# A change to a kernel

A Trainium2 kernel in raw Bass. Each change is traced through the code before it is run; then its result is given, and at the end why.

## The inputs

From the reference program:

~~~python
kernel_name = 'mk_adaln_d1_jaxref_r8_7c14a1'
~~~

The reference program's inputs, by name, type and shape:

~~~text
L0_attn_x: float32 [8, 512, 128]
L0_attn_A: float32 [64, 64]
L0_attn_Bw: float32 [64, 128]
L0_attn_Bb: float32 [64]
L0_attn_Cw: float32 [128, 64]
L0_attn_Cb: float32 [128]
L0_attn_Dw: float32 [128, 128]
L0_attn_Db: float32 [128]
L0_attn_W_ih: float32 [384, 128]
L0_attn_b_ih: float32 [384]
L0_attn_W_hh: float32 [384, 128]
L0_attn_b_hh: float32 [384]
L0_attn_proj_w: float32 [128, 128]
L0_attn_proj_b: float32 [128]
L0_attn_gate_w: float32 [2, 128]
L0_attn_gate_b: float32 [2]
L0_ffn_gate_w: float32 [8, 128]
L0_ffn_w1: float32 [8, 128, 512]
L0_ffn_b1: float32 [8, 512]
L0_ffn_w2: float32 [8, 512, 128]
L0_ffn_b2: float32 [8, 128]
L0_c: float32 [8, 128]
L0_wmod: float32 [128, 768]
~~~

## The kernel

This version passes the check below.

~~~python
import concourse.bass as bass
from concourse import mybir
from contextlib import ExitStack
F32 = mybir.dt.float32
BF16 = mybir.dt.bfloat16
ALU = mybir.AluOpType
ACT = mybir.ActivationFunctionType
AX = mybir.AxisListType
P = 128
B = 8
T = 16
NT = 32
SSM = 64
E = 8
FC = 4
EPS = 1e-5
ZS_COLS = 2 * B
BANK = 512
WIDE = 96
KB = 3
W_HH, W_IH, W_B, W_DG = 0, 3 * P, 6 * P, 7 * P
W_PROJ = W_DG + P + 2
W_ROUTE = W_PROJ + P
W_MOD = W_ROUTE + E
W_ALL = W_MOD + 6 * P
BI_OUT = 0
BI_B2 = BI_OUT + 2 * P + 2
BI_ALL = BI_B2 + E * P
CB_N, CB_IH, CB_HH = 0, 2, 5
CB_ALL = 8
C_ID, C_SCORE = 0, P
C_ALL = C_SCORE + E
Y_S, Y_G, Y_R = 0, P, P + 2
FFN0 = 10
SEED_STEPS = 6
BIAS_STEPS = 9
LOOP_FIRST, LOOP_TURNS = 4, 13
def adaln_kernel(nc, x, silu_in, weights, ssm_weights, w1, b1, w2, col_bias, bias_a, bias_b,
                 bias_const, const, out):
    ctx = ExitStack()
    with ctx:
        def sb(name, shape, dt=F32):
            return ctx.enter_context(nc.sbuf_tensor(name, shape, dt))
        def bank(name):
            return ctx.enter_context(nc.psum_tensor(name, [P, 512], F32))
        def sem(name):
            return ctx.enter_context(nc.semaphore(name))
        x_sb = sb("x_sb", [P, NT * P])
        w_sb = sb("w_sb", [P, W_ALL])
        ws_sb = sb("ws_sb", [SSM, SSM + P])
        w1_sb = sb("w1_sb", [P, E * FC * P])
        w2_sb = sb("w2_sb", [P, E * FC * P])
        b1_sb = sb("b1_sb", [P, E * FC])
        cb_sb = sb("cb_sb", [P, CB_ALL])
        gate_bias = sb("gate_bias", [P, 3])
        r_seed = sb("r_seed", [P, P])
        n_seed = sb("n_seed", [P, 2 * P])
        zs_seed = sb("zs_seed", [P, T * ZS_COLS])
        const_sb = sb("const_sb", [P, C_ALL])
        ba_sb = sb("ba_sb", [KB, BI_ALL])
        bb_sb = sb("bb_sb", [KB, BI_ALL])
        bc_sb = sb("bc_sb", [KB, KB])
        part_f = sb("part_f", [KB, BI_ALL])
        part_b = sb("part_b", [KB, BI_ALL], BF16)
        bias_bf = sb("bias_bf", [KB, BI_ALL], BF16)
        ones_bf = sb("ones_bf", [KB, P], BF16)
        ct_sb = sb("ct_sb", [P, B])
        ct_sig = sb("ct_sig", [P, B])
        ct_tok = sb("ct_tok", [P, P])
        mod = sb("mod", [P, 6 * P])
        mod_a = sb("mod_a", [P, 2 * P])
        mod_s = sb("mod_s", [P, 2 * P])
        h_hist = sb("h_hist", [P, 2, P])
        h_scan = sb("h_scan", [P, 2, 3 * WIDE])
        zeros = sb("zeros", [P, P])
        s_hist = sb("s_hist", [SSM, 2, P])
        r_fac = sb("r_fac", [P, 2, B, 2])
        z_fac = sb("z_fac", [P, 2, 2, B, 3])
        nhn = sb("nhn", [P, 2, B, 3])
        eps = sb("eps", [P, 1])
        half = sb("half", [P, 1])
        st1 = sb("st1", [P, 6])
        ve1 = sb("ve1", [P, 1])
        ve2 = sb("ve2", [P, 1])
        mv1 = sb("mv1", [P, 2])
        rs1 = sb("rs1", [P, 1])
        xn1 = sb("xn1", [P, P])
        xc1 = sb("xc1", [P, P])
        h1 = sb("h1", [P, P])
        h1T = sb("h1T", [P, 2, P])
        g_sb = sb("g_sb", [P, 2])
        yr_sb = sb("yr_sb", [P, P])
        mix = sb("mix", [P, P])
        mixg = sb("mixg", [P, P])
        x1_sb = sb("x1_sb", [P, 2, P])
        st2 = sb("st2", [P, 6])
        mv2 = sb("mv2", [P, 2])
        rs2 = sb("rs2", [P, 1])
        xn2 = sb("xn2", [P, P])
        xc2 = sb("xc2", [P, P])
        h2 = sb("h2", [P, P])
        h2T = sb("h2T", [P, 2, P])
        lmax = sb("lmax", [P, 1])
        ld = sb("ld", [P, E])
        sp = sb("sp", [P, E])
        sn = sb("sn", [P, E])
        rn = sb("rn", [P, E])
        ex = sb("ex", [P, E])
        esum = sb("esum", [P, 1])
        prob = sb("prob", [P, 1])
        score = sb("score", [P, E])
        top = sb("top", [P, 1])
        sel = sb("sel", [P, 2, E])
        hid_a = sb("hid_a", [P, 2, P])
        hid_b = sb("hid_b", [P, 2, P])
        acc = sb("acc", [P, 2, P])
        accg = sb("accg", [P, P])
        o_sb = sb("o_sb", [P, 2, P])
        nr_bank = [bank("nr_bank0"), bank("nr_bank1")]
        zs_bank = bank("zs_bank")
        hid_bank = [bank("hid_bank_a"), bank("hid_bank_b")]
        y_bank = [bank("y_bank0"), bank("y_bank1")]
        work = bank("work")
        c_loaded, s_loaded, m_loaded = sem("c_loaded"), sem("s_loaded"), sem("m_loaded")
        x0_loaded, w_loaded, x_loaded = sem("x0_loaded"), sem("w_loaded"), sem("x_loaded")
        w1_loaded, w2_loaded = sem("w1_loaded"), sem("w2_loaded")
        bias_step, ones_set = sem("bias_step"), sem("ones_set")
        ct_sig_done, ct_done, ct_ready = sem("ct_sig_done"), sem("ct_done"), sem("ct_ready")
        mod_filled, mod_copied, mod_step, mod_ready = (
            sem("mod_filled"), sem("mod_copied"), sem("mod_step"), sem("mod_ready"))
        state_zeroed, half_set, hist_ready = sem("state_zeroed"), sem("half_set"), sem("hist_ready")
        r_ready, z_ready, hn_ready = sem("r_ready"), sem("z_ready"), sem("hn_ready")
        sigr_ready, sig_ready = sem("sigr_ready"), sem("sig_ready")
        r_seeded, n_seeded, zs_seeded, seed_step = sem("r_seeded"), sem("n_seeded"), sem("zs_seeded"), sem("seed_step")
        pre_n_ready, hs_ready, tanh_ready, h_ready = (
            sem("pre_n_ready"), sem("hs_ready"), sem("tanh_ready"), sem("h_ready"))
        ve1_done, ve2_done, rs1_ready, rs2_ready = sem("ve1_done"), sem("ve2_done"), sem("rs1_ready"), sem("rs2_ready")
        ln1_step, ln1_ready, h1_step, h1_ready = sem("ln1_step"), sem("ln1_ready"), sem("h1_step"), sem("h1_ready")
        h1T_filled, h1T_ready = sem("h1T_filled"), sem("h1T_ready")
        y_filled, gates_ready, yr_ready, mix_ready = (
            sem("y_filled"), sem("gates_ready"), sem("yr_ready"), sem("mix_ready"))
        mixg_done, x1_ready, ln2_step, ln2_ready = sem("mixg_done"), sem("x1_ready"), sem("ln2_step"), sem("ln2_ready")
        h2_step, h2_ready, h2T_filled, h2T_ready = sem("h2_step"), sem("h2_ready"), sem("h2T_filled"), sem("h2T_ready")
        logits_filled, lmax_done, ld_ready, sp_ready = (
            sem("logits_filled"), sem("lmax_done"), sem("ld_ready"), sem("sp_ready"))
        route_step, prob_done, sel_ready = sem("route_step"), sem("prob_done"), sem("sel_ready")
        w1a_ready, w1b_ready, relu_a_ready, relu_b_ready = (
            sem("w1a_ready"), sem("w1b_ready"), sem("relu_a_ready"), sem("relu_b_ready"))
        w2_done, acc_done, accg_done, o_ready, stored = (
            sem("w2_done"), sem("acc_done"), sem("accg_done"), sem("o_ready"),
            [sem("stored0"), sem("stored1")])
        def ge(eng, s, n):
            if not isinstance(n, int) or n > 0:
                eng.wait_ge(s, n)
        def exists(tile):
            return not isinstance(tile, int) or 0 <= tile < NT
        def slots(eng, slot):
            for c in range(LOOP_FIRST):
                slot(c, c % 2, c // 2)
            with eng.Fori(0, LOOP_TURNS) as i:
                for q in range(2):
                    slot(i * 2 + (LOOP_FIRST + q), q, i + LOOP_FIRST // 2)
            for c in range(LOOP_FIRST + 2 * LOOP_TURNS, NT + 2):
                slot(c, c % 2, c // 2)
        def ffn_steps(c, q, t, lag):
            n = t - FFN0 - lag
            back = 0
            while n < 0:
                n += T
                back += 1
            return c - 1 - back, (q + 1 + back) % 2, n
        def tail(c, t):
            return isinstance(c, int) and c >= NT and (c, t) != (NT, 0)
        def hidden(block_b, c, t, s):
            banks = nr_bank if tail(c, t) and s % 2 else hid_bank
            return banks[block_b][:, 0:P]
        def prev(q, t):
            return (q, (t - 1) * B) if t else (1 - q, (T - 1) * B)
        def r_cols(q, t, width=B):
            return nr_bank[1 - q][:, 2 * P + t * B:2 * P + t * B + width]
        def n_pairs(q, t, width=B):
            return nr_bank[q][:, 2 * t * B:2 * (t * B + width)].rearrange("p (b k) -> p b k", k=2)
        def h_now(k, width=B):
            return h_scan[:, k, 0:3 * width].rearrange("p (b m) -> p b m", m=3)[:, :, 2]
        def z_cols(q, t, width=B):
            at = (q * T + t) * ZS_COLS
            return slice(at, min(at + width, BANK))
        def s_cols(q, t):
            at = (q * T + t) * ZS_COLS + B
            return slice(at, at + B)
        def zs_half(q):
            return zs_bank[:, q * T * ZS_COLS:(q + 1) * T * ZS_COLS]
        mod_sa, mod_ca, mod_ga, mod_sb, mod_cb, mod_gb = (mod[:, k * P:(k + 1) * P] for k in range(6))
        ident = const_sb[:, C_ID:C_ID + P]
        ones_tok = ones_bf[:, :]
        block = ctx.enter_context(nc.Block())
        @block.sync
        def _(eng):
            eng.dma_start(ct_sb[:, :], silu_in[:, :]).then_inc(c_loaded, 16)
            eng.dma_start(x_sb[:, 0:P], x[:, 0:P]).then_inc(x0_loaded, 16)
            eng.dma_start(const_sb[:, :], const[:, :]).then_inc(s_loaded, 16)
            eng.dma_start(ws_sb[:, :], ssm_weights[:, :]).then_inc(s_loaded, 16)
            eng.dma_start(cb_sb[:, :], col_bias[:, :]).then_inc(s_loaded, 16)
            eng.dma_start(b1_sb[:, :], b1[:, :]).then_inc(s_loaded, 16)
            eng.dma_start(x_sb[:, P:], x[:, P:]).then_inc(x_loaded, 16)
            eng.dma_start(w1_sb[:, :], w1[:, :]).then_inc(w1_loaded, 16)
            eng.dma_start(w2_sb[:, :], w2[:, :]).then_inc(w2_loaded, 16)
            def slot(c, q, pair):
                j = c - 2
                if exists(j):
                    ge(eng, o_ready, j + 1)
                    if isinstance(j, int):
                        dst = out[:, j * P:(j + 1) * P]
                    else:
                        dst = out[:, bass.ds(j * P, P)]
                    eng.dma_start(dst, o_sb[:, q, :]).then_inc(stored[q], 16)
            slots(eng, slot)
            for q in range(2):
                eng.wait_ge(stored[q], 16 * NT // 2)
        @block.gpsimd
        def _(eng):
            eng.memset(h_scan[:, :, :], 0.0).then_inc(state_zeroed, 1)
            eng.memset(nhn[:, :, :, :], 0.0).then_inc(state_zeroed, 1)
            eng.memset(r_fac[:, :, :, 0], 0.0).then_inc(state_zeroed, 1)
            eng.memset(z_fac[:, :, 0, :, 0], 0.0).then_inc(state_zeroed, 1)
            eng.memset(z_fac[:, :, 0, :, 1], -1.0).then_inc(state_zeroed, 1)
            eng.memset(s_hist[:, 1, (T - 1) * B:], 0.0).then_inc(state_zeroed, 1)
            eng.memset(zeros[:, :], 0.0).then_inc(half_set, 1)
            eng.memset(half[:, :], -0.5).then_inc(half_set, 1)
            eng.memset(eps[:, :], EPS).then_inc(half_set, 1)
            eng.wait_ge(half_set, 3)
            def rstd(j, mv, ve, rs, step, ve_done, rs_ready):
                ge(eng, step, 2 * j + 2)
                nc.gpsimd.tensor_tensor(ve[:, :], mv[:, 1:2], eps[:, :], ALU.add).then_inc(ve_done, 1)
                ge(eng, ve_done, j + 1)
                nc.gpsimd.tensor_tensor(rs[:, :], ve[:, :], half[:, :], ALU.pow).then_inc(rs_ready, 1)
            def pre_rstd(j):
                rstd(j, mv1, ve1, rs1, ln1_step, ve1_done, rs1_ready)
            def pre_modulate(j):
                ge(eng, ln1_ready, j + 1)
                ge(eng, h1T_filled, j)
                nc.gpsimd.tensor_tensor(xc1[:, :], xn1[:, :], mod_ca, ALU.mult).then_inc(h1_step, 1)
                ge(eng, h1_step, j + 1)
                nc.gpsimd.tensor_tensor(h1[:, :], xc1[:, :], mod_sa, ALU.add).then_inc(h1_ready, 1)
            def slot(c, q, pair):
                if exists(c + 1):
                    pre_rstd(c + 1)
                j = c - 1
                if exists(j):
                    ge(eng, mix_ready, j + 1)
                    nc.gpsimd.tensor_tensor(mixg[:, :], mix[:, :], mod_ga, ALU.mult).then_inc(mixg_done, 1)
                    ge(eng, mixg_done, j + 1)
                    xs = x_sb[:, j * P:(j + 1) * P] if isinstance(j, int) else x_sb[:, bass.ds(j * P, P)]
                    nc.gpsimd.tensor_tensor(x1_sb[:, 1 - q, :], mixg[:, :], xs, ALU.add).then_inc(x1_ready, 1)
                if exists(c + 1):
                    pre_modulate(c + 1)
                if exists(j):
                    rstd(j, mv2, ve2, rs2, ln2_step, ve2_done, rs2_ready)
                    ge(eng, ln2_ready, j + 1)
                    nc.gpsimd.tensor_tensor(xc2[:, :], xn2[:, :], mod_cb, ALU.mult).then_inc(h2_step, 1)
                    ge(eng, h2_step, j + 1)
                    nc.gpsimd.tensor_tensor(h2[:, :], xc2[:, :], mod_sb, ALU.add).then_inc(h2_ready, 1)
                j = c - 2
                if exists(j):
                    ge(eng, acc_done, E * (j + 1))
                    ge(eng, o_ready, j)
                    nc.gpsimd.tensor_tensor(accg[:, :], acc[:, q, :], mod_gb, ALU.mult).then_inc(accg_done, 1)
                    ge(eng, accg_done, j + 1)
                    ge(eng, stored[q], pair * 16 - 16)
                    nc.gpsimd.tensor_tensor(o_sb[:, q, :], accg[:, :], x1_sb[:, q, :], ALU.add).then_inc(o_ready, 1)
            pre_rstd(0)
            eng.wait_ge(mod_ready, 1)
            pre_modulate(0)
            slots(eng, slot)
        @block.scalar
        def _(eng):
            eng.dma_start(w_sb[:, W_MOD:], weights[:, W_MOD:]).then_inc(m_loaded, 16)
            eng.dma_start(ba_sb[:, :], bias_a[:, :]).then_inc(w_loaded, 16)
            eng.dma_start(bb_sb[:, :], bias_b[:, :]).then_inc(w_loaded, 16)
            eng.dma_start(bc_sb[:, :], bias_const[:, :]).then_inc(w_loaded, 16)
            eng.dma_start(w_sb[:, 0:W_MOD], weights[:, 0:W_MOD]).then_inc(w_loaded, 16)
            eng.wait_ge(c_loaded, 16)
            nc.scalar.activation(ct_sig[:, :], ct_sb[:, :], ACT.Sigmoid).then_inc(ct_sig_done, 1)
            for k in range(2):
                eng.wait_ge(mod_filled, k + 1)
                nc.scalar.copy(mod[:, k * 3 * P:(k + 1) * 3 * P],
                               nr_bank[k][:, 0:3 * P]).then_inc(mod_copied, 1)
            def pre_transposed(j, q):
                ge(eng, h1T_filled, j + 1)
                nc.scalar.copy(h1T[:, q, :], work[:, 0:P]).then_inc(h1T_ready, 1)
            def seed_r(q):
                nc.scalar.copy(r_cols(q, 0, P), r_seed[:, :]).then_inc(r_seeded, 1)
            def slot(c, q, pair):
                for t in range(T):
                    g = c * T + t
                    if exists(c):
                        ge(eng, r_ready, g + 1)
                        nc.scalar.activation(r_fac[:, t % 2, :, 1], r_cols(q, t),
                                             ACT.Sigmoid).then_inc(sigr_ready, 1)
                        ge(eng, z_ready, g + 1)
                        nc.scalar.activation(z_fac[:, t % 2, :, :, 2],
                                             zs_bank[:, z_cols(q, t, ZS_COLS)].rearrange("p (g b) -> p g b", b=B),
                                             ACT.Sigmoid).then_inc(sig_ready, 1)
                        ge(eng, pre_n_ready, g + 1)
                        nc.scalar.activation(nhn[:, t % 2, :, 0:3:2],
                                             n_pairs(q, t)[:, :, 1:2].to_broadcast([P, B, 2]),
                                             ACT.Tanh).then_inc(tanh_ready, 1)
                        if t == 3 and exists(c + 1):
                            seed_r(1 - q)
                    j, jq, s = ffn_steps(c, q, t, 0)
                    if exists(j):
                        ge(eng, w1a_ready, j * T + s + 1)
                        u = s // 2 * FC + s % 2 * 2
                        nc.scalar.activation(hid_a[:, s % 2, :], hidden(0, c, t, s), ACT.Relu,
                                             bias=b1_sb[:, u:u + 1]).then_inc(relu_a_ready, 1)
                    if exists(c + 1):
                        if t == 7:
                            pre_transposed(c + 1, 1 - q)
                    j = c - 1
                    if exists(j):
                        if t == 2:
                            ge(eng, y_filled, j + 1)
                            nc.scalar.activation(g_sb[:, :], work[:, Y_G:Y_G + 2], ACT.Sigmoid).then_inc(gates_ready, 1)
                            ge(eng, gates_ready, j + 1)
                            nc.scalar.activation(yr_sb[:, :], work[:, Y_R:Y_R + P], ACT.Copy,
                                                 scale=g_sb[:, 1:2]).then_inc(yr_ready, 1)
                        if t == 9:
                            ge(eng, h2T_filled, j + 1)
                            nc.scalar.copy(h2T[:, 1 - q, :], work[:, 0:P]).then_inc(h2T_ready, 1)
                        if t == 12:
                            ge(eng, ld_ready, j + 1)
                            ge(eng, sel_ready, j)
                            nc.scalar.activation(sp[:, :], ld[:, :], ACT.Sigmoid).then_inc(sp_ready, 1)
                            nc.scalar.activation(sn[:, :], ld[:, :], ACT.Sigmoid, scale=-1.0).then_inc(sp_ready, 1)
            eng.wait_ge(seed_step, SEED_STEPS)
            eng.wait_ge(mod_copied, 2)
            seed_r(0)
            pre_transposed(0, 0)
            slots(eng, slot)
        @block.vector
        def _(eng):
            eng.wait_ge(ct_sig_done, 1)
            nc.vector.tensor_tensor(ct_sig[:, :], ct_sig[:, :], ct_sb[:, :], ALU.mult).then_inc(ct_done, 1)
            eng.wait_ge(ct_done, 1)
            nc.vector.tensor_copy(ct_tok[:, :].rearrange("p (t b) -> p t b", b=B),
                                  ct_sig[:, :].unsqueeze(1).to_broadcast([P, T, B])).then_inc(ct_ready, 1)
            def layer_norm(j, xs, st, mv, rs, xn, step, rs_ready, ready, part):
                if part == 0:
                    nc.vector.bn_stats(st[:, :], xs).then_inc(step, 1)
                if part == 1:
                    if isinstance(j, int):
                        ge(eng, step, 2 * j + 1)
                    nc.vector.bn_aggr(mv[:, :], st[:, :]).then_inc(step, 1)
                if part == 2:
                    ge(eng, rs_ready, j + 1)
                    nc.vector.tensor_scalar(xn[:, :], xs, mv[:, 0:1], rs[:, 0:1],
                                            ALU.subtract, ALU.mult).then_inc(ready, 1)
            def pre(j, part):
                xs = x_sb[:, j * P:(j + 1) * P] if isinstance(j, int) else x_sb[:, bass.ds(j * P, P)]
                if part == 2:
                    ge(eng, h1_step, j)
                layer_norm(j, xs, st1, mv1, rs1, xn1, ln1_step, rs1_ready, ln1_ready, part)
            eng.wait_ge(x0_loaded, 16)
            for part in range(3):
                pre(0, part)
            eng.wait_ge(mod_copied, 2)
            pair = mod[:, :].rearrange("p (s k n) -> p s k n", k=3, n=P)
            ma = mod_a[:, :].rearrange("p (s n) -> p s n", n=P)
            ms = mod_s[:, :].rearrange("p (s n) -> p s n", n=P)
            nc.vector.tensor_scalar(pair[:, :, 1, :], pair[:, :, 1, :], 1.0, None, ALU.add).then_inc(mod_step, 1)
            nc.vector.tensor_scalar(ms, pair[:, :, 2, :], 0.0, 2.0, ALU.is_ge, ALU.mult).then_inc(mod_step, 1)
            nc.vector.scalar_tensor_tensor(out=ma, in0=pair[:, :, 2, :], scalar=-1.0, in1=pair[:, :, 2, :],
                                           op0=ALU.mult, op1=ALU.max).then_inc(mod_step, 1)
            eng.wait_ge(mod_step, 3)
            nc.vector.tensor_scalar(ma, ma, 0.25, None, ALU.max).then_inc(mod_step, 1)
            eng.wait_ge(mod_step, 4)
            nc.vector.scalar_tensor_tensor(out=pair[:, :, 2, :], in0=ms, scalar=-1.0, in1=ma,
                                           op0=ALU.add, op1=ALU.mult).then_inc(mod_ready, 1)
            eng.wait_ge(s_loaded, 64)
            eng.wait_ge(half_set, 3)
            nc.vector.tensor_tensor(gate_bias[:, :], cb_sb[:, CB_IH:CB_IH + 3], cb_sb[:, CB_HH:CB_HH + 3],
                                    ALU.add).then_inc(seed_step, 1)
            eng.wait_ge(seed_step, 1)
            nc.vector.tensor_scalar(r_seed[:, :], zeros[:, :], gate_bias[:, 0:1], None, ALU.add).then_inc(seed_step, 1)
            seed_v = zs_seed[:, :].rearrange("p (t g b) -> p t g b", g=2, b=B)
            zero_v = zeros[:, :].rearrange("p (t b) -> p t b", b=B)
            seed_n = n_seed[:, :].rearrange("p (c k) -> p c k", k=2)
            for g in range(2):
                nc.vector.tensor_scalar(seed_v[:, :, g, :], zero_v, gate_bias[:, 1 + g:2 + g], None,
                                        ALU.add).then_inc(seed_step, 1)
                nc.vector.tensor_scalar(seed_n[:, :, g], zeros[:, :], cb_sb[:, CB_N + g:CB_N + g + 1], None,
                                        ALU.add).then_inc(seed_step, 1)
            eng.wait_ge(seed_step, SEED_STEPS)
            eng.wait_ge(mod_copied, 2)
            def seed_zs(q, part):
                half = slice(part * P, (part + 1) * P)
                nc.vector.tensor_copy(zs_half(q)[:, half], zs_seed[:, half]).then_inc(zs_seeded, 1)
            def seed_n_part(q, part):
                half = slice(part * P, (part + 1) * P)
                nc.vector.tensor_copy(nr_bank[q][:, half], n_seed[:, half]).then_inc(n_seeded, 1)
            seed_n_part(0, 0)
            seed_n_part(0, 1)
            eng.wait_ge(mod_filled, 3)
            seed_zs(0, 0)
            seed_zs(0, 1)
            nc.vector.memset(ones_bf[:, :], 1.0).then_inc(ones_set, 1)
            eng.wait_ge(w_loaded, 64)
            n = 0
            def step(ins):
                nonlocal n
                n += 1
                ins.then_inc(bias_step, 1)
                eng.wait_ge(bias_step, n)
            step(nc.vector.tensor_tensor(part_f[:, :], ba_sb[:, :], bb_sb[:, :], ALU.add))
            for k in range(3):
                mask = bc_sb[:, k:k + 1]
                step(nc.vector.tensor_copy(part_b[:, :], part_f[:, :]))
                if k == 0:
                    step(nc.vector.tensor_scalar(bias_bf[:, :], part_b[:, :], mask, None, ALU.mult))
                else:
                    step(nc.vector.scalar_tensor_tensor(out=bias_bf[:, :], in0=part_b[:, :], scalar=mask,
                                                        in1=bias_bf[:, :], op0=ALU.mult, op1=ALU.add))
                if k < 2:
                    step(nc.vector.tensor_tensor(part_f[:, :], part_f[:, :], part_b[:, :], ALU.subtract))
            eng.wait_ge(x_loaded, 16)
            eng.wait_ge(state_zeroed, 6)
            def route(j, jq, t):
                if t == 10:
                    ge(eng, logits_filled, j + 1)
                    nc.vector.reduce_max(lmax[:, :], work[:, 0:E], AX.X).then_inc(lmax_done, 1)
                if t == 11:
                    ge(eng, lmax_done, j + 1)
                    nc.vector.tensor_scalar(ld[:, :], work[:, 0:E], lmax[:, 0:1], None,
                                            ALU.subtract).then_inc(ld_ready, 1)
                    ge(eng, ld_ready, j + 1)
                    nc.vector.scalar_tensor_tensor(out=score[:, :], in0=ld[:, :], scalar=0.0,
                                                   in1=const_sb[:, C_SCORE:C_SCORE + E],
                                                   op0=ALU.is_ge, op1=ALU.mult).then_inc(route_step, 1)
                if t == 12:
                    ge(eng, route_step, 5 * j + 1)
                    nc.vector.reduce_max(top[:, :], score[:, :], AX.X).then_inc(route_step, 1)
                    ge(eng, sp_ready, 2 * j + 2)
                    nc.vector.reciprocal(rn[:, :], sn[:, :]).then_inc(route_step, 1)
                if t == 13:
                    ge(eng, route_step, 5 * j + 3)
                    nc.vector.tensor_tensor(ex[:, :], sp[:, :], rn[:, :], ALU.mult).then_inc(route_step, 1)
                    ge(eng, route_step, 5 * j + 4)
                    nc.vector.reduce_sum(esum[:, :], ex[:, :], AX.X).then_inc(route_step, 1)
                    ge(eng, route_step, 5 * j + 5)
                    nc.vector.reciprocal(prob[:, :], esum[:, :]).then_inc(prob_done, 1)
                if t == 14:
                    ge(eng, prob_done, j + 1)
                    nc.vector.tensor_scalar(sel[:, jq, :], score[:, :], top[:, 0:1], prob[:, 0:1],
                                            ALU.is_equal, ALU.mult).then_inc(sel_ready, 1)
            def slot(c, q, pair):
                for t in range(T):
                    g = c * T + t
                    pq, pc = prev(q, t)
                    k = t % 2
                    cols = slice(t * B, (t + 1) * B)
                    if exists(c) and (c, t) != (0, 0) if isinstance(c, int) else True:
                        ge(eng, h_ready, g)
                        nc.vector.tensor_copy(nhn[:, k, :, 1], h_now(1 - k))
                    if exists(c):
                        ge(eng, sigr_ready, g + 1)
                        ge(eng, hn_ready, g + 1)
                        pairs = nr_bank[q][:, 2 * t * B:2 * (t + 1) * B]
                        nc.vector.tensor_tensor_scan(pairs, r_fac[:, k, :, :].rearrange("p b k -> p (b k)"), pairs,
                                                     0.0, ALU.mult, ALU.add).then_inc(pre_n_ready, 1)
                    if not isinstance(c, int) or 0 < g <= NT * T:
                        if isinstance(c, int):
                            ge(eng, h_ready, g)
                        nc.vector.tensor_copy(h_hist[:, pq, pc:pc + B], h_now(1 - k)).then_inc(hist_ready, 1)
                    if exists(c):
                        if t in (1, 2) and exists(c + 1):
                            seed_n_part(1 - q, t - 1)
                        ge(eng, sig_ready, g + 1)
                        nc.vector.tensor_tensor(s_hist[:, q, cols], zs_bank[0:SSM, s_cols(q, t)],
                                                z_fac[0:SSM, k, 1, :, 2], ALU.mult).then_inc(hs_ready, 1)
                        if t in (4, 5) and exists(c + 1):
                            seed_zs(1 - q, t - 4)
                        ge(eng, tanh_ready, g + 1)
                        nc.vector.tensor_tensor_scan(h_scan[:, k, 0:3 * B],
                                                     z_fac[:, k, 0, :, :].rearrange("p b m -> p (b m)"),
                                                     nhn[:, k, :, :].rearrange("p b m -> p (b m)"),
                                                     0.0, ALU.mult, ALU.add).then_inc(h_ready, 1)
                    if exists(c - 1) and t == 14:
                        route(c - 1, 1 - q, t)
                    j, jq, s = ffn_steps(c, q, t, 0)
                    if exists(j):
                        ge(eng, w1b_ready, j * T + s + 1)
                        u = s // 2 * FC + s % 2 * 2 + 1
                        nc.vector.tensor_scalar(hid_b[:, s % 2, :], hidden(1, c, t, s), b1_sb[:, u:u + 1], 0.0,
                                                ALU.add, ALU.max).then_inc(relu_b_ready, 1)
                    j, jq, s = ffn_steps(c, q, t, 4)
                    if exists(j) and s % 2 == 0:
                        e = s // 2
                        ge(eng, w2_done, j * T + 2 * e + 2)
                        if e == 0:
                            ge(eng, sel_ready, j + 1)
                            nc.vector.tensor_scalar(acc[:, jq, :], y_bank[0][:, 0:P], sel[:, jq, 0:1], None,
                                                    ALU.mult).then_inc(acc_done, 1)
                        else:
                            ge(eng, acc_done, E * j + e)
                            nc.vector.scalar_tensor_tensor(out=acc[:, jq, :], in0=y_bank[e % 2][:, 0:P],
                                                           scalar=sel[:, jq, e:e + 1], in1=acc[:, jq, :],
                                                           op0=ALU.mult, op1=ALU.add).then_inc(acc_done, 1)
                    if exists(c - 1) and 10 <= t <= 13:
                        route(c - 1, 1 - q, t)
                    if exists(c + 1) and t in (1, 2, 4):
                        pre(c + 1, min(t - 1, 2))
                    j = c - 1
                    if exists(j):
                        if t == 3:
                            ge(eng, yr_ready, j + 1)
                            ge(eng, mixg_done, j)
                            nc.vector.scalar_tensor_tensor(out=mix[:, :], in0=work[:, Y_S:Y_S + P],
                                                           scalar=g_sb[:, 0:1], in1=yr_sb[:, :],
                                                           op0=ALU.mult, op1=ALU.add).then_inc(mix_ready, 1)
                        if t in (5, 6, 7):
                            if t == 5:
                                ge(eng, x1_ready, j + 1)
                            if t == 7:
                                ge(eng, h2_step, j)
                            layer_norm(j, x1_sb[:, 1 - q, :], st2, mv2, rs2, xn2, ln2_step, rs2_ready, ln2_ready, t - 5)
            slots(eng, slot)
        @block.tensor
        def _(eng):
            mm = nc.tensor.matmul
            eng.wait_ge(ct_ready, 1)
            eng.wait_ge(m_loaded, 16)
            for k in range(2):
                wm = w_sb[:, W_MOD + k * 3 * P:W_MOD + (k + 1) * 3 * P]
                mm(nr_bank[k][:, 0:3 * P], ct_tok[:, :], wm, start=True, stop=True)
                mm(nr_bank[k][:, 3 * P:BANK], ct_tok[:, :], wm[:, 0:BANK - 3 * P],
                   start=False, stop=True, skip_group_check=True).then_inc(mod_filled, 1)
            mm(zs_bank[:, :], ct_tok[:, :], w_sb[:, W_MOD:W_MOD + BANK], start=True, stop=True).then_inc(mod_filled, 1)
            def pre(j, q, part):
                if part == 0:
                    ge(eng, h1_ready, j + 1)
                    nc.tensor.transpose(work[:, 0:P], h1[:, :], ident).then_inc(h1T_filled, 1)
                if part == 1:
                    ge(eng, n_seeded, 2 * j + 2)
                    ge(eng, h1T_ready, j + 1)
                    mm(n_pairs(q, 0, P)[:, :, 1], w_sb[:, W_IH + 2 * P:W_IH + 3 * P], h1T[:, q, :],
                       start=False, stop=True, skip_group_check=True)
                if part == 2:
                    ge(eng, r_seeded, j + 1)
                    mm(r_cols(q, 0, P), w_sb[:, W_IH:W_IH + P], h1T[:, q, :],
                       start=False, stop=True, skip_group_check=True)
                if part in (3, 4):
                    g = part - 3
                    w = (W_IH + P, W_B)[g]
                    ge(eng, zs_seeded, 2 * j + 2)
                    mm(zs_half(q).rearrange("p (t g b) -> p t g b", g=2, b=B)[:, :, g, :], w_sb[:, w:w + P],
                       h1T[:, q, :], start=False, stop=True, skip_group_check=True)
            eng.wait_ge(s_loaded, 64)
            pre(0, 0, 0)
            eng.wait_ge(w_loaded, 64)
            for part in range(1, 5):
                pre(0, 0, part)
            eng.wait_ge(state_zeroed, 6)
            def state_space(q, t, pq, pc):
                mm(zs_bank[0:SSM, s_cols(q, t)], ws_sb[:, 0:SSM], s_hist[:, pq, pc:pc + B],
                   start=False, stop=True, skip_group_check=True)
            state_space(0, 0, 1, (T - 1) * B)
            eng.wait_ge(bias_step, BIAS_STEPS)
            eng.wait_ge(ones_set, 1)
            loaded = []
            def second_layer(c, q, t):
                j, jq, s = ffn_steps(c, q, t, 1)
                if exists(j):
                    if not loaded:
                        eng.wait_ge(w2_loaded, 16)
                        loaded.append(1)
                    e = s // 2
                    y = y_bank[e % 2][:, 0:P]
                    if s % 2 == 0:
                        ge(eng, acc_done, E * j + e - 1)
                        mm(y, ones_tok, bias_bf[:, BI_B2 + e * P:BI_B2 + (e + 1) * P], start=True, stop=False)
                    u = (e * FC + s % 2 * 2) * P
                    ge(eng, relu_a_ready, j * T + s + 1)
                    mm(y, hid_a[:, s % 2, :], w2_sb[:, u:u + P], start=False, stop=False)
                    ge(eng, relu_b_ready, j * T + s + 1)
                    mm(y, hid_b[:, s % 2, :], w2_sb[:, u + P:u + 2 * P], start=False,
                       stop=s % 2 == 1).then_inc(w2_done, 1)
            def slot(c, q, pair):
                for t in range(T):
                    g = c * T + t
                    pq, pc = prev(q, t)
                    if exists(c):
                        ge(eng, h_ready, g)
                        h = h_now((t + 1) % 2, WIDE)
                        mm(r_cols(q, t, WIDE), w_sb[:, W_HH:W_HH + P], h,
                           start=False, stop=True, skip_group_check=True).then_inc(r_ready, 1)
                        if t == 4 and exists(c + 1):
                            ge(eng, r_seeded, c + 2)
                        mm(n_pairs(q, t, WIDE)[:, :, 0], w_sb[:, W_HH + 2 * P:W_HH + 3 * P], h,
                           start=False, stop=True, skip_group_check=True).then_inc(hn_ready, 1)
                        z_at = z_cols(q, t, WIDE)
                        mm(zs_bank[:, z_at], w_sb[:, W_HH + P:W_HH + 2 * P], h[:, 0:z_at.stop - z_at.start],
                           start=False, stop=True, skip_group_check=True).then_inc(z_ready, 1)
                    if not tail(c, t):
                        second_layer(c, q, t)
                    j = c - 1
                    if exists(j):
                        jq = 1 - q
                        if t == 0:
                            ge(eng, ld_ready, j)
                            mm(work[:, 0:2 * P + 2], ones_tok, bias_bf[:, BI_OUT:BI_OUT + 2 * P + 2],
                               start=True, stop=False)
                            mm(work[:, 0:P + 2], h1T[:, jq, :], w_sb[:, W_DG:W_DG + P + 2], start=False, stop=False)
                        if t == 1:
                            ge(eng, hist_ready, c * T)
                            mm(work[:, Y_R:Y_R + P], h_hist[:, jq, 0:P], w_sb[:, W_PROJ:W_PROJ + P],
                               start=False, stop=False)
                        if t == 2:
                            mm(work[:, Y_S:Y_S + P], s_hist[:, jq, :], ws_sb[:, SSM:SSM + P],
                               start=False, stop=True).then_inc(y_filled, 1)
                        if t == 9:
                            ge(eng, h2_ready, j + 1)
                            if exists(c + 1):
                                ge(eng, h1T_ready, c + 2)
                            nc.tensor.transpose(work[:, 0:P], h2[:, :], ident).then_inc(h2T_filled, 1)
                        if t == 10:
                            ge(eng, h2T_ready, j + 1)
                            mm(work[:, 0:E], h2T[:, jq, :], w_sb[:, W_ROUTE:W_ROUTE + E],
                               start=True, stop=True).then_inc(logits_filled, 1)
                    if exists(c + 1):
                        if t == 7:
                            ge(eng, mix_ready, c)
                            pre(c + 1, 1 - q, 0)
                    j, jq, s = ffn_steps(c, q, t, 0)
                    u = (s // 2 * FC + s % 2 * 2) * P
                    if exists(j):
                        if not loaded:
                            eng.wait_ge(w1_loaded, 16)
                        if s == 0:
                            ge(eng, h2T_ready, j + 1)
                        mm(hidden(0, c, t, s), w1_sb[:, u:u + P], h2T[:, jq, :],
                           start=True, stop=True).then_inc(w1a_ready, 1)
                    nt = t + 1
                    recur = exists(c) and (nt < T or exists(c + 1))
                    if recur:
                        ge(eng, hs_ready, g + 1)
                        ge(eng, tanh_ready, g + 1)
                        if t in (4, 5) and exists(c + 1):
                            ge(eng, zs_seeded, 2 * c - 1 + t)
                    if exists(j):
                        mm(hidden(1, c, t, s), w1_sb[:, u + P:u + 2 * P], h2T[:, jq, :],
                           start=True, stop=True).then_inc(w1b_ready, 1)
                    if recur:
                        state_space(q if nt < T else 1 - q, nt % T, q, t * B)
                    if exists(c + 1) and t in (8, 11, 12, 13):
                        pre(c + 1, 1 - q, max(t - 9, 1))
                    if tail(c, t):
                        second_layer(c, q, t)
            slots(eng, slot)
def kernel(**inputs):
    import numpy as np
    import concourse.bacc as bacc
    from concourse.bass_utils import run_bass_kernel_spmd
    a = {k.removeprefix("L0_"): np.asarray(v) for k, v in inputs.items()}
    f32 = np.float32
    def zeros(*shape):
        return np.zeros(shape, f32)
    x = a["attn_x"].reshape(B, NT, T, P).transpose(2, 0, 1, 3).reshape(P, NT * P)
    bw = zeros(P, P)
    bw[:, 0:SSM] = a["attn_Bw"].T
    weights = np.concatenate([a["attn_W_hh"].T, a["attn_W_ih"].T, bw, a["attn_Dw"].T, a["attn_gate_w"].T,
                              a["attn_proj_w"].T, a["ffn_gate_w"].T, a["wmod"]], axis=1)
    ssm_weights = np.concatenate([a["attn_A"].T, a["attn_Cw"].T], axis=1)
    w1 = a["ffn_w1"].transpose(1, 0, 2).reshape(P, E * FC * P)
    w2 = a["ffn_w2"].reshape(E, FC, P, P).transpose(2, 0, 1, 3).reshape(P, E * FC * P)
    b1 = a["ffn_b1"].reshape(E * FC, P).T
    bb = zeros(P)
    bb[0:SSM] = a["attn_Bb"]
    b_ih, b_hh = a["attn_b_ih"].reshape(3, P), a["attn_b_hh"].reshape(3, P)
    col_bias = np.stack([b_hh[2], b_ih[2], b_ih[0], b_ih[1], bb, b_hh[0], b_hh[1], zeros(P)], axis=1)
    def rows(out_row, b2):
        return np.tile(np.concatenate([out_row, b2]), (KB, 1))
    bias_a = rows(np.concatenate([a["attn_Cb"], a["attn_gate_b"], a["attn_proj_b"]]), a["ffn_b2"].reshape(-1))
    bias_b = rows(np.concatenate([a["attn_Db"], zeros(2), zeros(P)]), zeros(E * P))
    part_mask = np.eye(KB, dtype=f32)
    const = zeros(P, C_ALL)
    const[:, C_ID:C_ID + P] = np.eye(P, dtype=f32)
    const[:, C_SCORE:C_SCORE + E] = np.arange(E, 0, -1, dtype=f32)
    arrays = dict(x=x, silu_in=a["c"].T, weights=weights, ssm_weights=ssm_weights, w1=w1, b1=b1, w2=w2,
                  col_bias=col_bias, bias_a=bias_a, bias_b=bias_b, bias_const=part_mask, const=const)
    nc = bacc.Bacc("TRN2", target_bir_lowering=False, num_devices=1)
    feeds, args = {}, []
    for name, array in arrays.items():
        array = np.ascontiguousarray(array)
        feeds[f"in_{name}"] = array
        args.append(nc.dram_tensor(f"in_{name}", array.shape, mybir.dt.from_np(array.dtype),
                                   kind="ExternalInput").ap())
    args.append(nc.dram_tensor("out_0", (P, NT * P), F32, kind="ExternalOutput").ap())
    adaln_kernel(nc, *args)
    r = run_bass_kernel_spmd(nc, [feeds], core_ids=[0])
    o = np.asarray(r.results[0]["out_0"]).reshape(T, B, NT, P)
    return np.ascontiguousarray(o.transpose(1, 2, 0, 3).reshape(B, NT * T, P))
~~~

## The check

Each version is built for the chip and then run in the instruction-level simulator with its race detector on. The run must end, and the outputs must be finite and agree with the reference within bounds. A version can fail by a data race, a semaphore race, a deadlock, NaN or inf, wrong values, a read of memory that it has not written, or a refusal by the build. The simulator fills memory that was never written with NaN and refuses most reads of bytes that still belong to an earlier tile.

## Change 1, to the kernel above

~~~diff
--- before.py
+++ after.py
@@ -458,40 +458,17 @@
                     pq, pc = prev(q, t)
                     k = t % 2
                     cols = slice(t * B, (t + 1) * B)
-                    if exists(c) and (c, t) != (0, 0) if isinstance(c, int) else True:
-                        ge(eng, h_ready, g)
-                        nc.vector.tensor_copy(nhn[:, k, :, 1], h_now(1 - k))
                     if exists(c):
                         ge(eng, sigr_ready, g + 1)
                         ge(eng, hn_ready, g + 1)
                         pairs = nr_bank[q][:, 2 * t * B:2 * (t + 1) * B]
                         nc.vector.tensor_tensor_scan(pairs, r_fac[:, k, :, :].rearrange("p b k -> p (b k)"), pairs,
                                                      0.0, ALU.mult, ALU.add).then_inc(pre_n_ready, 1)
-                    if not isinstance(c, int) or 0 < g <= NT * T:
-                        if isinstance(c, int):
-                            ge(eng, h_ready, g)
-                        nc.vector.tensor_copy(h_hist[:, pq, pc:pc + B], h_now(1 - k)).then_inc(hist_ready, 1)
                     if exists(c):
                         if t in (1, 2) and exists(c + 1):
                             seed_n_part(1 - q, t - 1)
-                        ge(eng, sig_ready, g + 1)
-                        nc.vector.tensor_tensor(s_hist[:, q, cols], zs_bank[0:SSM, s_cols(q, t)],
-                                                z_fac[0:SSM, k, 1, :, 2], ALU.mult).then_inc(hs_ready, 1)
-                        if t in (4, 5) and exists(c + 1):
-                            seed_zs(1 - q, t - 4)
-                        ge(eng, tanh_ready, g + 1)
-                        nc.vector.tensor_tensor_scan(h_scan[:, k, 0:3 * B],
-                                                     z_fac[:, k, 0, :, :].rearrange("p b m -> p (b m)"),
-                                                     nhn[:, k, :, :].rearrange("p b m -> p (b m)"),
-                                                     0.0, ALU.mult, ALU.add).then_inc(h_ready, 1)
                     if exists(c - 1) and t == 14:
                         route(c - 1, 1 - q, t)
-                    j, jq, s = ffn_steps(c, q, t, 0)
-                    if exists(j):
-                        ge(eng, w1b_ready, j * T + s + 1)
-                        u = s // 2 * FC + s % 2 * 2 + 1
-                        nc.vector.tensor_scalar(hid_b[:, s % 2, :], hidden(1, c, t, s), b1_sb[:, u:u + 1], 0.0,
-                                                ALU.add, ALU.max).then_inc(relu_b_ready, 1)
                     j, jq, s = ffn_steps(c, q, t, 4)
                     if exists(j) and s % 2 == 0:
                         e = s // 2
@@ -505,6 +482,26 @@
                             nc.vector.scalar_tensor_tensor(out=acc[:, jq, :], in0=y_bank[e % 2][:, 0:P],
                                                            scalar=sel[:, jq, e:e + 1], in1=acc[:, jq, :],
                                                            op0=ALU.mult, op1=ALU.add).then_inc(acc_done, 1)
+                    if exists(c):
+                        ge(eng, sig_ready, g + 1)
+                        nc.vector.tensor_tensor(s_hist[:, q, cols], zs_bank[0:SSM, s_cols(q, t)],
+                                                z_fac[0:SSM, k, 1, :, 2], ALU.mult).then_inc(hs_ready, 1)
+                        if t in (4, 5) and exists(c + 1):
+                            seed_zs(1 - q, t - 4)
+                        ge(eng, tanh_ready, g + 1)
+                        nc.vector.tensor_tensor_scan(h_scan[:, k, 0:3 * B],
+                                                     z_fac[:, k, 0, :, :].rearrange("p b m -> p (b m)"),
+                                                     nhn[:, k, :, :].rearrange("p b m -> p (b m)"),
+                                                     0.0, ALU.mult, ALU.add).then_inc(h_ready, 1)
+                        ge(eng, h_ready, g + 1)
+                        nc.vector.tensor_copy(nhn[:, 1 - k, :, 1], h_now(k))
+                        nc.vector.tensor_copy(h_hist[:, q, cols], h_now(k)).then_inc(hist_ready, 1)
+                    j, jq, s = ffn_steps(c, q, t, 0)
+                    if exists(j):
+                        ge(eng, w1b_ready, j * T + s + 1)
+                        u = s // 2 * FC + s % 2 * 2 + 1
+                        nc.vector.tensor_scalar(hid_b[:, s % 2, :], hidden(1, c, t, s), b1_sb[:, u:u + 1], 0.0,
+                                                ALU.add, ALU.max).then_inc(relu_b_ready, 1)
                     if exists(c - 1) and 10 <= t <= 13:
                         route(c - 1, 1 - q, t)
                     if exists(c + 1) and t in (1, 2, 4):
~~~

### Trace

1. Hunks in order.
 - First hunk, removed: the `nhn[:, k, :, 1]` copy at the step's head, and the `h_hist[:, pq, pc:pc + B]` copy with its `hist_ready` increment and `h_ready` waits.
 - First hunk, moved: the `s_hist` product, `seed_zs` and the `h_scan` scan go below the `acc` block; `hid_b` goes below them.
 - Second hunk: the moved block, plus `ge(eng, h_ready, g + 1)`, a copy to `nhn[:, 1 - k, :, 1]`, and a copy to `h_hist[:, q, cols]` with `hist_ready`; then `hid_b`.
 - No shape, tensor or semaphore is new.

2. Does each h reach the same nhn slot? Formerly step g=1 (k=1) copied `h_now(0)` to `nhn[:,1]`. Now step g=0 (k=0) copies `h_now(0)` to `nhn[:,1]`. At g=0 the old code made no copy, and `nhn` is zero from the memset covered by `state_zeroed` 6. In the loop, at c=4, t=0, the value comes from c=3, t=15, which writes `nhn[:,0]`; that matches k=0. The extra copy at g=511 is read by nobody.

3. Is the scan's output visible to the copies? The Trainium skill's VectorE page says DRAIN does not make a same-engine read-after-write safe. The line `ge(eng, h_ready, g + 1)` waits on the scan's own increment: 1 at g=0, 65 at g=64, 512 at g=511. All increments come from Vector scans, one per step.

4. The `nhn` copy has no increment; is it finished before the scan at g+1 reads it? After it on Vector come the `h_hist` copy and the g+1 `tensor_tensor_scan(pairs...)` with `pre_n_ready`. ScalarE waits for `pre_n_ready` g+2, runs Tanh, and Vector waits for `tanh_ready` g+2. VectorE is a strict FIFO, so that chain passes the copy. Tanh for g+1 writes columns `0:3:2`, while the copy writes column 1, so the bytes are disjoint. The slot's earlier reader, the scan at g-1, finished before `h_ready` reached g+1.

5. `h_hist` indices and counts. The old t=0 target `(1-q, (T-1)*B)` becomes, one step earlier, q and columns 120:128 at t=15. Count after slot c-1 is 16c. PE waits `ge(eng, hist_ready, c * T)`: 16 at c=1, 512 at c=32. 32·16=512 copies are issued under `exists(c)`, so the old extra copy at (32,0) is not missing.

6. Can the earlier `h_hist` write hit a PE read? PE reads buffer 0 (tile 0) at c=1, t=1. Vector next writes buffer 0 at c=2, t=0, after `h_ready` 33, which needs `sig_ready` 33 and so `z_ready` 33 from a later PE matmul. Ordered.

7. `h_scan` reuse: the g scan overwrites slot k, holding g-2's h. PE read it at g-1, before its matmuls at g, and `sig_ready` g+1 implies those completed. The copies' reads of slot k precede its rewrite at g+2, with `h_ready` waits between.

8. Can `acc` before `hs_ready` close a cycle? At c=1, t=14, s=0, e=0, it waits `w2_done` 2. PE issues the second such increment at t=12 (lag 1, s=1), needing `relu_a_ready` and `relu_b_ready` 2, both from t=11. `sel_ready` 1 comes from `route` at t=14, still above `acc`. In the middle, e=1 at (2,0) waits 4, given by (1,14). In the tail `second_layer` is last in its step, yet the needed one is two steps back and needs `relu_b` three back. No wait reaches the moved block of the same step.

9. Does earlier `acc` touch a bank PE is writing? At (1,14) it reads `y_bank[0]`; PE's lag-1 work is s=3, bank 1. PE returns to bank 0 for e=2 after `ge(eng, acc_done, E * j + e - 1)` = 1. In-place `acc` keeps its `acc_done` wait. For the reused acc buffer, gpsimd's read of tile j-2 precedes its `h2_ready` for tile j, which leads to `sel_ready`.

10. Does `hid_b` moving down starve PE? Its `w1b_ready` wait follows PE's `hs_ready` and `tanh_ready` waits; the hs increment is already above it and tanh needs only `pre_n_ready`. PE needs `relu_b` only for the next step's `second_layer`, or for step s-1 in the tail.

11. Other banks: `seed_n_part` still follows `sigr_ready` and precedes the scan giving `h_ready`, so PE's next write to `nr_bank[1-q]` is later. `seed_zs` likewise follows `sig_ready`, and PE waits for its `zs_seeded` before its next write to `zs_bank`. At (32,1) PE reuses `nr_bank` for hidden output; at (32,0) it waited for `relu_a` and `relu_b` of (31,15), which follow Tanh and the last pairs scan. That closes the tail.

12. The operands are the same SBUF copies as before, only with other indices, so they stay legal. The riskiest access is the new read of `h_now(k)` immediately behind its scan, closed by `ge(eng, h_ready, g + 1)`. No fault was found; the forecast is a pass.

Verdict before the run: it passes the check (chance of passing: 95 in 100).

### Result

The version passed the check.

## Why change 1 passed

A near version deadlocked:

~~~text
DeadlockException: Deadlock detected!
simulate(): machine quiescent with 28 timeline(s) still parked — deadlock:
  core 0 I-154: parked on SemWait { wait: SyncWait { sync_type: semaphore, id: 137, ant_name: Some("ln1_step"), wait_mode: sem_ge_imm, wait_value: Some(8), wait_reg: None }, receive_overhead_ns: 35 }
  core 0 I-2088: parked on SemWait { wait: SyncWait { sync_type: semaphore, id: 161, ant_name: Some("sel_ready"), wait_mode: sem_ge_imm, wait_value: Some(1), wait_reg: None }, receive_overhead_ns: 7 }
[cut]
~~~

From that version to this one:

~~~diff
--- before.py
+++ after.py
@@ -468,4 +468,6 @@
                         if t in (1, 2) and exists(c + 1):
                             seed_n_part(1 - q, t - 1)
+                    if exists(c - 1) and t == 14:
+                        route(c - 1, 1 - q, t)
                     j, jq, s = ffn_steps(c, q, t, 4)
                     if exists(j) and s % 2 == 0:
@@ -495,6 +497,4 @@
                         nc.vector.tensor_copy(nhn[:, 1 - k, :, 1], h_now(k))
                         nc.vector.tensor_copy(h_hist[:, q, cols], h_now(k)).then_inc(hist_ready, 1)
-                    if exists(c - 1) and t == 14:
-                        route(c - 1, 1 - q, t)
                     j, jq, s = ffn_steps(c, q, t, 0)
                     if exists(j):
~~~

The easiest place to break was the queue order on Vector at c=1, t=14. There `ffn_steps(c, q, t, 4)` gives s=0, e=0, and the acc block executes `ge(eng, sel_ready, j + 1)`, a wait for 1. The only increment of `sel_ready` is in `route` at t=14, on the same Vector stream. The change brings acc ahead of the recurrence, but `if exists(c - 1) and t == 14: route(c - 1, 1 - q, t)` stays above acc, so the increment is issued before the wait.

The near version placed that call below acc and the recurrence. Vector then waited for an increment standing behind its own wait. The message shows this: I-2088 is parked on `sel_ready` at 1. I-154, parked on `ln1_step` at 8, fits `2 * j + 2` with j=3, Pool's pre_rstd in slot c=2; it is likely a follower, since Vector never reaches `pre(3, 1)`.

The rule comes from the code: an in-order stream cannot pass a wait whose only increment lies later in it. The new early copies hold through `ge(eng, h_ready, g + 1)`, needed because the Trainium skill's VectorE page says DRAIN does not make a same-engine read-after-write safe. A version without that wait was not run.

On a chip. No chip run of this version is shown, and a pass in the simulator leaves that open.

The trace in hindsight. The forecast was right. Step 8 decided it: "still above `acc`" is the order the near version broke, and its figures recount correctly (`w2_done` 2 from t=12, relu counts 2 from t=11, 4 at (2,0) from (1,14)).

Step 10 is false in "tanh needs only `pre_n_ready`": ScalarE also passes `r_ready` and `z_ready` at g+1 before Tanh. Both come from PE matmuls issued earlier in the same step, so its conclusion stands.

Steps 3 and 4 correctly close the new copies, the second through the intervening Vector ops and the Tanh chain. The pass settles, in the simulator, the doubts about moved `hid_b`, the `hist_ready` count of 512 and the bank reuse at (32,1). No step rested on left-out lines.

To carry over. When consumer blocks are reordered on one in-order engine stream, find for each moved wait the increment it needs, and check that any increment issued by that same stream still stands above the wait at the first trip.
